# A change to a kernel

A Trainium2 kernel in Tile. Each change is traced through the code before it is run; then its result is given, and at the end why.

## The inputs

From the reference program:

~~~python
kernel_name = 'mk_xattn_ffn_d2_seqx_r4_0a30f8'
~~~

The reference program's inputs, by name, type and shape:

~~~text
x: float32 [16, 112, 256]
ctx_1024: float32 [16, 375, 256]
mask_BxS_bk1: bool [16, 112]
L0_xattn_Wq: float32 [256, 1024]
L0_xattn_Wk: float32 [256, 1024]
L0_xattn_Wv: float32 [256, 1024]
L0_xattn_Wo: float32 [1024, 256]
L0_xattn_bo: float32 [256]
L0_ffn_gate_w: float32 [2, 256]
L0_ffn_w1: float32 [2, 256, 1024]
L0_ffn_b1: float32 [2, 1024]
L0_ffn_w2: float32 [2, 1024, 256]
L0_ffn_b2: float32 [2, 256]
L0_ffn_sw1: float32 [256, 1024]
L0_ffn_sb1: float32 [1024]
L0_ffn_sw2: float32 [1024, 256]
L0_ffn_sb2: float32 [256]
L1_ffn_weight_int8: int8 [256, 256]
L1_ffn_weight_scale: float32 [256, 1]
L1_ffn_bias: float32 [256]
~~~

## The kernel

This version passes the check below.

~~~python
from contextlib import ExitStack
import concourse.bass as bass
import concourse.tile as tile
from concourse import bass_isa, mybir
from concourse._compat import with_exitstack
from concourse.masks import make_identity
F32 = mybir.dt.float32
I32 = mybir.dt.int32
BF16 = mybir.dt.bfloat16
I8 = mybir.dt.int8
U8 = mybir.dt.uint8
AF = mybir.ActivationFunctionType
ALU = mybir.AluOpType
AX = mybir.AxisListType
PSUM = bass.MemoryType.PSUM
P = 128
B, S, D = 16, 112, 256
SK = 375
KC, NKC = 125, 3
H, DH = 16, 64
INNER = H * DH
HID = 1024
DC = D // P
MC = INNER // P
FC = HID // P
GB = 2
NG = B // GB
GT = GB * S
EPS_LN = 1e-5
EPS_Q = 1e-5
NEG_BIG = 1e9
QSCALE = DH ** -0.5
ESCALE = D ** -0.5
ROUND = 1.5 * 2.0**23
UN = 4
UD = INNER // UN
WARM = 4
RSQRT_SEED = 0x5F3759DF
@with_exitstack
def tile_kernel(
    ctx: ExitStack,
    tc: tile.TileContext,
    x,
    ctx_in,
    mask_t,
    wq,
    wk,
    wv,
    wo,
    bo,
    gate_wt,
    w1,
    b1_t,
    w2,
    b2_t,
    sw1,
    sb1_t,
    sw2,
    sb2_t,
    wi8_t,
    wscale,
    bias,
    out,
):
    nc = tc.nc
    ctx.enter_context(tc.manual_schedule())
    wpool = ctx.enter_context(tc.tile_pool(name="weights", bufs=1))
    const = ctx.enter_context(tc.tile_pool(name="const", bufs=1))
    ctxp = ctx.enter_context(tc.tile_pool(name="ctx", bufs=6))
    tmp = ctx.enter_context(tc.tile_pool(name="tmp", bufs=2))
    small = ctx.enter_context(tc.tile_pool(name="small", bufs=4))
    first_att = ExitStack()
    awpool = first_att.enter_context(tc.tile_pool(name="att_weights", bufs=1))
    act = first_att.enter_context(tc.tile_pool(name="act", bufs=2))
    ps_sc = ctx.enter_context(tc.tile_pool(name="ps_sc", bufs=2, space=PSUM))
    ps_pp = ctx.enter_context(tc.tile_pool(name="ps_pp", bufs=1, space=PSUM))
    ps_pa = ctx.enter_context(tc.tile_pool(name="ps_pa", bufs=1, space=PSUM))
    ps_gen = ctx.enter_context(tc.tile_pool(name="ps_gen", bufs=2, space=PSUM))
    def gen(name):
        return ps_gen.tile([P, 512], F32, tag="gen", name=name)
    def turned(name):
        return ps_pp.tile([P, 512], F32, tag="pp", name=name)
    xall = const.tile([S, B, D], F32, tag="x", name="x")
    xs = [xall[:, b, :] for b in range(B)]
    ctx_nat = {}
    def load_ctx(b, again=False):
        t = ctxp.tile([KC, NKC, D], F32, tag="ctx_nat", name=f"ctx{b}_{int(again)}", bufs=3)
        nc.sync.dma_start(out=t, in_=ctx_in[b].rearrange("(c p) d -> p c d", p=KC))
        ctx_nat[b] = t
    def weight(src, name, dma, parts=1, pool=wpool):
        rows, cols = src.shape
        t = pool.tile([P, rows // P, cols], F32, tag=name, name=name)
        view = src.rearrange("(c p) n -> p c n", p=P)
        step = cols // parts
        for i in range(parts):
            sl = slice(i * step, (i + 1) * step)
            dma.dma_start(out=t[:, :, sl], in_=view[:, :, sl])
        return t
    t = ctxp.tile([KC, NKC, D], F32, tag="ctx_nat", name="ctx0_0", bufs=3)
    view = ctx_in[0].rearrange("(c p) d -> p c d", p=KC)
    nc.scalar.dma_start(out=t[:S], in_=view[:S])
    nc.sync.dma_start(out=xall[:, 0:2, :], in_=x[0:2].rearrange("b s d -> s b d"))
    nc.sync.dma_start(out=t[S:], in_=view[S:])
    ctx_nat[0] = t
    ones = const.tile([1, P], F32, tag="ones", name="ones")
    nc.vector.memset(ones, 1.0)
    nc.scalar.activation(ones[:, 0:1], ones[:, 1:2], AF.Identity)
    first_w = {
        n: awpool.tile([P, DC, INNER], F32, tag=n, name=n) for n in ("wk", "wq", "wv")
    }
    for k in range(UN):
        sl = slice(k * UD, (k + 1) * UD)
        for n, src, dma in (("wk", wk, nc.sync), ("wq", wq, nc.scalar), ("wv", wv, nc.sync)):
            dma.dma_start(
                out=first_w[n][:, :, sl], in_=src.rearrange("(c p) n -> p c n", p=P)[:, :, sl]
            )
        if k == 1:
            load_ctx(1)
    wk_sb, wq_sb, wv_sb = (first_w[n] for n in ("wk", "wq", "wv"))
    nc.sync.dma_start(out=xall[:, 2:4, :], in_=x[2:4].rearrange("b s d -> s b d"))
    wo_sb = weight(wo, "wo", nc.sync, 1, awpool)
    nc.sync.dma_start(out=xall[:, 4:, :], in_=x[4:].rearrange("b s d -> s b d"))
    sw1_sb = weight(sw1, "sw1", nc.sync)
    sw2_sb = weight(sw2, "sw2", nc.sync)
    w1_sb = [None, None]
    w2_sb = [None, None]
    for e in (1, 0):
        w1_sb[e] = weight(w1[e], f"w1_{e}", nc.sync)
        w2_sb[e] = weight(w2[e], f"w2_{e}", nc.sync)
    idle = tmp.tile([P, SK], F32, tag="e", name="idle", bufs=2)
    nc.vector.memset(idle, 0.0)
    pi = gen("pi")
    for _ in range(WARM):
        nc.tensor.matmul(pi[:, :SK], idle[:, :P], idle, start=True, stop=True)
    ident = const.tile([P, P], F32, tag="ident", name="ident")
    make_identity(nc, ident)
    def row_to_all(src, name):
        t = const.tile([S, D], F32, tag=name, name=name)
        nc.gpsimd.dma_start(out=t, in_=src.partition_broadcast(S))
        return t
    def small_const(src, name, dtype=F32):
        t = const.tile(list(src.shape), dtype, tag=name, name=name)
        nc.gpsimd.dma_start(out=t, in_=src)
        return t
    bo_bc = row_to_all(bo, "bo")
    gw_sb = small_const(gate_wt, "gate")
    b1_sb = small_const(b1_t, "b1")
    sb1_sb = small_const(sb1_t, "sb1")
    b2_sb = small_const(b2_t, "b2")
    sb2_sb = small_const(sb2_t, "sb2")
    mask_sb = small_const(mask_t, "mask", I32)
    ws_bc = row_to_all(wscale, "wscale")
    bias_bc = row_to_all(bias, "bias")
    wi8_sb = tmp.tile([P, DC, D // 4], I32, tag="m1", name="wi8")
    nc.gpsimd.dma_start(out=wi8_sb, in_=wi8_t.rearrange("(c p) n -> p c n", p=P))
    b2sum = const.tile([P, DC], F32, tag="b2sum", name="b2sum")
    negb = const.tile([S, B], F32, tag="negb", name="negb")
    wi_sb = const.tile([P, DC, D], BF16, tag="wi", name="wi")
    def late_constants():
        nc.vector.tensor_tensor(b2sum, b2_sb[:, 0, :], b2_sb[:, 1, :], ALU.add)
        nc.vector.tensor_tensor(b2sum, b2sum, sb2_sb, ALU.add)
        nc.vector.tensor_scalar(negb, mask_sb.bitcast(U8), 1.0, NEG_BIG, ALU.subtract, ALU.mult)
        nc.vector.tensor_copy(wi_sb, wi8_sb.bitcast(I8))
    def rsqrt(v, n, name):
        y = small.tile([S, n], F32, tag=f"rs_y{n}", name=f"y_{name}")
        t = small.tile([S, n], F32, tag=f"rs_t{n}", name=f"t_{name}")
        nc.vector.tensor_scalar(
            y.bitcast(I32), v.bitcast(I32), 1, None, ALU.logical_shift_right
        )
        nc.vector.tensor_scalar(
            y.bitcast(I32), y.bitcast(I32), -1.0, float(RSQRT_SEED), ALU.mult, ALU.add
        )
        w = small.tile([S, n], F32, tag=f"rs_w{n}", name=f"w_{name}")
        nc.vector.tensor_scalar(w, v, -0.5, None, ALU.mult)
        for _ in range(3):
            if n == 1:
                nc.vector.scalar_tensor_tensor(t, y, w, y, ALU.mult, ALU.mult)
            else:
                nc.vector.tensor_tensor(t, y, y, ALU.mult)
                nc.vector.tensor_tensor(t, t, w, ALU.mult)
            nc.vector.scalar_tensor_tensor(y, t, 1.5, y, ALU.add, ALU.mult)
        return y
    def stats(bs, name):
        n = len(bs)
        mv = small.tile([S, n, 2], F32, tag=f"mv{n}", name=f"mv_{name}")
        for i, b in enumerate(bs):
            st = small.tile([S, 6], F32, tag="bn", name=f"bn_{name}_{i}")
            nc.vector.bn_stats(st, xs[b])
            nc.vector.bn_aggr(mv[:, i, :], st)
        v = small.tile([S, n], F32, tag=f"var{n}", name=f"var_{name}")
        nc.vector.tensor_scalar(v, mv[:, :, 1], EPS_LN, None, ALU.add)
        return mv, rsqrt(v, n, name)
    def normalize(b, mv, rstd, i, name):
        xn = tmp.tile([S, D], F32, tag="xn", name=f"xn_{name}_{b}", bufs=4)
        nc.vector.tensor_scalar(
            xn, xs[b], mv[:, i, 0:1], rstd[:, i : i + 1], ALU.subtract, ALU.mult
        )
        return xn
    def transposed(dst, src, name):
        pt = gen(f"pt_{name}")
        for c in range(DC):
            nc.tensor.transpose(
                pt[:, c * S : (c + 1) * S], src[:, c * P : (c + 1) * P], ident[:S, :S]
            )
        nc.scalar.copy(dst, pt[:, : DC * S].rearrange("p (c s) -> p c s", c=DC))
    ctxT, kT, vv, qT, xT0 = {}, {}, {}, {}, {}
    def ctxT_part(b, dc):
        if dc == 0:
            ctxT[b] = ctxp.tile([P, DC, SK], F32, tag="ctxT", name=f"ctxT{b}")
        pt = gen(f"pc_{b}_{dc}")
        for c in range(NKC):
            nc.tensor.transpose(
                pt[:, c * KC : (c + 1) * KC],
                ctx_nat[b][:, c, dc * P : (dc + 1) * P],
                ident[:KC, :KC],
            )
        if b == 0:
            nc.scalar.copy(ctxT[b][:, dc, :], pt[:, :SK])
        else:
            nc.vector.tensor_copy(ctxT[b][:, dc, :], pt[:, :SK])
    def make_kT(b, m):
        pk = gen(f"pk_{b}_{m}")
        for dc in range(DC):
            nc.tensor.matmul(
                pk[:, :SK],
                wk_sb[:, dc, m * P : (m + 1) * P],
                ctxT[b][:, dc, :],
                start=(dc == 0),
                stop=(dc == DC - 1),
            )
        t = act.tile([P, SK], F32, tag="kT", name=f"kT_{b}_{m}", bufs=4)
        nc.scalar.copy(t, pk[:, :SK])
        kT[b, m] = t
    def make_v(b, k, cs):
        if cs[0] == 0:
            vv[b, k] = act.tile([KC, NKC, UD], F32, tag="v", name=f"v_{b}_{k}", bufs=2)
        pv = gen(f"pv_{b}_{k}_{cs[0]}")
        for n, c in enumerate(cs):
            for dc in range(DC):
                nc.tensor.matmul(
                    pv[:KC, n * UD : (n + 1) * UD],
                    ctxT[b][:, dc, c * KC : (c + 1) * KC],
                    wv_sb[:, dc, k * UD : (k + 1) * UD],
                    start=(dc == 0),
                    stop=(dc == DC - 1),
                )
        n = len(cs)
        nc.vector.tensor_copy(
            vv[b, k][:, cs[0] : cs[0] + n, :],
            pv[:KC, : n * UD].rearrange("p (c n) -> p c n", c=n),
        )
    norm0 = {}
    def q_norm(g):
        bs = range(g * GB, (g + 1) * GB)
        mv, rstd = stats(bs, f"l0_{g}")
        norm0[g] = [normalize(b, mv, rstd, i, "l0") for i, b in enumerate(bs)]
        for b in bs:
            nc.gpsimd.tensor_tensor(xs[b], xs[b], bo_bc, ALU.add)
    def q_turn(g, i):
        if i == 0:
            xT0[g] = act.tile([P, DC, GT], F32, tag="xT0", name=f"xT0_{g}", bufs=1)
        transposed(xT0[g][:, :, i * S : (i + 1) * S], norm0[g][i], f"x0_{g}_{i}")
    def make_q(g, m):
        pq = gen(f"pq_{g}_{m}")
        for dc in range(DC):
            nc.tensor.matmul(
                pq[:, :GT],
                wq_sb[:, dc, m * P : (m + 1) * P],
                xT0[g][:, dc, :],
                start=(dc == 0),
                stop=(dc == DC - 1),
            )
        t = act.tile([P, GT], F32, tag="qT", name=f"qT_{g}_{m}", bufs=MC + 2)
        if m % 2:
            nc.vector.tensor_scalar(t, pq[:, :GT], QSCALE, None, ALU.mult)
        else:
            nc.scalar.mul(t, pq[:, :GT], QSCALE)
        qT[g, m] = t
    probs, pTs, oT = {}, {}, {}
    soft = {}
    def scores(u):
        b, k = divmod(u, UN)
        g, i = divmod(b, GB)
        for j2 in range(2):
            m = 2 * k + j2
            sc = ps_sc.tile([P, 2, 512], F32, tag="sc", name=f"sc_{b}_{m}")
            for j in range(2):
                r = slice(j * DH, (j + 1) * DH)
                nc.tensor.matmul(
                    sc[:S, j, :SK],
                    qT[g, m][r, i * S : (i + 1) * S],
                    kT[b, m][r, :],
                    start=True,
                    stop=True,
                )
            nmax = small.tile([S, 2], F32, tag="nmax", name=f"nmax_{b}_{m}")
            nc.vector.tensor_reduce(nmax, sc[:S, :, :SK], AX.X, ALU.max, negate=True)
            soft[u, j2] = (sc, nmax)
        probs[u] = []
    def exps(u, j2):
        sc, nmax = soft.pop((u, j2))
        den = small.tile([S, 2], F32, tag="den", name=f"den_{u}_{j2}")
        for j in range(2):
            p = act.tile([S, SK], F32, tag="p", name=f"p_{u}_{j2}_{j}", bufs=8)
            nc.scalar.activation(
                p, sc[:S, j, :SK], AF.Exp, bias=nmax[:, j : j + 1], accum_out=den[:, j : j + 1]
            )
            probs[u].append(p)
        soft[u, j2] = den
    def divide(u, j2):
        den = soft.pop((u, j2))
        rden = small.tile([S, 2], F32, tag="rden", name=f"rden_{u}_{j2}")
        nc.vector.reciprocal(rden, den)
        for j in range(2):
            p = probs[u][2 * j2 + j]
            nc.gpsimd.tensor_scalar(p, p, rden[:, j : j + 1], None, ALU.mult)
    def probs_T(p, name, on_act, pool, tag, bufs):
        pt = turned(f"pp_{name}")
        for c in range(NKC):
            nc.tensor.transpose(
                pt[:KC, c * S : (c + 1) * S], p[:, c * KC : (c + 1) * KC], ident[:S, :S]
            )
        t = pool.tile([KC, NKC * S], F32, tag=tag, name=f"pT_{name}", bufs=bufs)
        if on_act:
            nc.scalar.copy(t, pt[:KC, : NKC * S])
        else:
            nc.vector.tensor_copy(t, pt[:KC, : NKC * S])
        return t
    def unit_T(u, h):
        b, k = divmod(u, UN)
        pTs[u, h] = probs_T(probs[u][h], f"{b}_{k}_{h}", h >= 2, act, "pT", 8)
    def weighted(u):
        b, k = divmod(u, UN)
        if k == 0:
            oT[b] = act.tile([P, MC, S], F32, tag="oT", name=f"oT_{b}")
        pa = ps_pa.tile([P, 512], F32, tag="pa", name=f"pa_{b}_{k}")
        for j2 in range(2):
            for c in range(NKC):
                for j in range(2):
                    h = 2 * j2 + j
                    nc.tensor.matmul(
                        pa[j * DH : (j + 1) * DH, j2 * S : (j2 + 1) * S],
                        vv[b, k][:, c, h * DH : (h + 1) * DH],
                        pTs[u, h][:, c * S : (c + 1) * S],
                        start=(c == 0),
                        stop=(c == NKC - 1),
                    )
        nc.vector.tensor_copy(
            oT[b][:, 2 * k : 2 * k + 2, :],
            pa[:, : 2 * S].rearrange("p (c s) -> p c s", c=2),
        )
    ffn_in, norm1 = {}, {}
    def attention_out(b):
        po = gen(f"po_{b}")
        for m in range(MC):
            nc.tensor.matmul(
                po[:S, :D], oT[b][:, m, :], wo_sb[:, m, :], start=(m == 0), stop=(m == MC - 1)
            )
        nc.vector.tensor_tensor(xs[b], po[:S, :D], xs[b], ALU.add)
        mv, rstd = stats([b], f"l1_{b}")
        norm1[b] = normalize(b, mv, rstd, 0, "l1")
    def ffn_turn(b):
        g, i = divmod(b, GB)
        if i == 0:
            ffn_in[g] = [
                tmp.tile([P, DC, GT], F32, tag=f"ffn_x{k}", name=f"ffn_x{k}_{g}") for k in range(2)
            ]
        xT, m1T = ffn_in[g]
        sl = slice(i * S, (i + 1) * S)
        xn = norm1[b]
        transposed(xT[:, :, sl], xn, f"x1_{b}")
    def gate(b):
        g, i = divmod(b, GB)
        xT, m1T = ffn_in[g]
        sl = slice(i * S, (i + 1) * S)
        xn = norm1[b]
        pg = gen(f"pg_{b}")
        for dc in range(DC):
            nc.tensor.matmul(
                pg[:S, :2], xT[:, dc, sl], gw_sb[:, dc, :], start=(dc == 0), stop=(dc == DC - 1)
            )
        gs = small.tile([S, 2], F32, tag="gs", name=f"gs_{b}")
        nc.vector.tensor_copy(gs, pg[:S, :2])
        second = small.tile([S, 1], F32, tag="second", name=f"second_{b}")
        nc.vector.tensor_tensor(second, gs[:, 1:2], gs[:, 0:1], ALU.is_gt)
        m1 = tmp.tile([S, D], F32, tag="m1", name=f"m1_{b}")
        nc.gpsimd.tensor_scalar(m1, xn, second, None, ALU.mult)
        norm1[b] = m1
    def ffn_turn_masked(b):
        g, i = divmod(b, GB)
        transposed(ffn_in[g][1][:, :, i * S : (i + 1) * S], norm1[b], f"m1_{b}")
    class Experts:
        def __init__(self, g):
            self.g, self.n, self.before = g, 0, None
            self.acc = None
            xT, m1T = ffn_in[g]
            self.steps = []
            for k, (src, wa, ba, wb) in enumerate(
                (
                    (xT, sw1_sb, sb1_sb, sw2_sb),
                    (m1T, w1_sb[1], b1_sb[:, 1, :], w2_sb[1]),
                    (xT, w1_sb[0], b1_sb[:, 0, :], w2_sb[0]),
                )
            ):
                self.steps += [(k, f, src, wa, ba, wb) for f in range(FC)]
        def second_layer(self, n, hT):
            _, f, _, _, _, wb = self.steps[n]
            for dc in range(DC):
                nc.tensor.matmul(
                    self.acc[:, dc, :GT],
                    wb[:, f, dc * P : (dc + 1) * P],
                    hT,
                    start=(n == 0),
                    stop=(n == len(self.steps) - 1),
                )
        def run(self, count):
            g = self.g
            if self.acc is None:
                self.acc = ps_sc.tile([P, 2, 512], F32, tag="sc", name=f"acc_{g}")
            for _ in range(count):
                n = self.n
                if n == len(self.steps):
                    return
                k, f, src, wa, ba, wb = self.steps[n]
                if k == 2 and f == 0:
                    xT, m1T = ffn_in[g]
                    nc.gpsimd.tensor_tensor(xT, xT, m1T, ALU.subtract)
                ph = gen(f"ph_{g}_{n}")
                for dc in range(DC):
                    nc.tensor.matmul(
                        ph[:, :GT],
                        wa[:, dc, f * P : (f + 1) * P],
                        src[:, dc, :],
                        start=(dc == 0),
                        stop=(dc == DC - 1),
                    )
                hT = tmp.tile([P, GT], F32, tag="hT", name=f"hT_{g}_{n}", bufs=3)
                if n % 2:
                    nc.vector.tensor_scalar(hT, ph[:, :GT], ba[:, f : f + 1], 0.0, ALU.add, ALU.max)
                else:
                    nc.scalar.activation(hT, ph[:, :GT], AF.Relu, bias=ba[:, f : f + 1])
                if self.before is not None:
                    self.second_layer(n - 1, self.before)
                self.before = hT
                self.n += 1
        def end(self):
            g = self.g
            self.second_layer(len(self.steps) - 1, self.before)
            yT = []
            for dc in range(DC):
                t = tmp.tile([P, GT], F32, tag="yT", name=f"yT_{g}_{dc}")
                nc.scalar.activation(t, self.acc[:, dc, :GT], AF.Identity, bias=b2sum[:, dc : dc + 1])
                yT.append(t)
            self.yT = yT
        def add(self):
            g, yT = self.g, self.yT
            for i in range(GB):
                b = g * GB + i
                py = gen(f"py_{b}")
                for dc in range(DC):
                    nc.tensor.transpose(
                        py[:S, dc * P : (dc + 1) * P], yT[dc][:, i * S : (i + 1) * S], ident
                    )
                nc.vector.tensor_tensor(xs[b], py[:S, :D], xs[b], ALU.add)
            mv, rstd = stats(range(g * GB, (g + 1) * GB), f"l2_{g}")
            for i in range(GB):
                norm2[g * GB + i] = normalize(g * GB + i, mv, rstd, i, "l2")
    norm2, xT2, es, rdens, aT = {}, {}, {}, {}, {}
    def second_1(b):
        xT2[b] = tmp.tile([P, DC, S], F32, tag="xT2", name=f"xT2_{b}")
        transposed(xT2[b], norm2[b], f"x2_{b}")
    def second_2(b):
        pe = gen(f"pe_{b}")
        for dc in range(DC):
            nc.tensor.matmul(
                pe[:S, :SK], xT2[b][:, dc, :], ctxT[b][:, dc, :], start=(dc == 0), stop=(dc == DC - 1)
            )
        e = tmp.tile([S, SK], F32, tag="e", name=f"e_{b}", bufs=2)
        nc.vector.tensor_scalar(e, pe[:S, :SK], ESCALE, negb[:, b : b + 1], ALU.mult, ALU.add)
        nmax = small.tile([S, 1], F32, tag="nmax2", name=f"nmax2_{b}")
        nc.vector.tensor_reduce(nmax, e, AX.X, ALU.max, negate=True)
        den = small.tile([S, 1], F32, tag="den2", name=f"den2_{b}")
        nc.scalar.activation(e, e, AF.Exp, bias=nmax, accum_out=den)
        rdens[b] = den
        es[b] = e
    def second_3(b):
        aT[b] = probs_T(es[b], f"l2_{b}", b % 2 == 0, tmp, "aT", 2)
    def second_4(b):
        pa = gen(f"pa2_{b}")
        for c in range(NKC):
            nc.tensor.matmul(
                pa[:S, :D],
                aT[b][:, c * S : (c + 1) * S],
                ctx_nat[b][:, c, :],
                start=(c == 0),
                stop=(c == NKC - 1),
            )
        rden = small.tile([S, 1], F32, tag="rden2", name=f"rden2_{b}")
        nc.vector.reciprocal(rden, rdens[b])
        nc.vector.scalar_tensor_tensor(xs[b], pa[:S, :D], rden, xs[b], ALU.mult, ALU.add)
    amax = const.tile([S, B], F32, tag="amax", name="amax")
    x3T = []
    def third(bs):
        mv, rstd = stats(bs, f"l3_{bs[0]}")
        rows = [normalize(b, mv, rstd, i, "l3") for i, b in enumerate(bs[:2])]
        for i, b in enumerate(bs):
            xn = rows[i]
            transposed(x3T[0][:, b, :, :], xn, f"x3_{b}")
            nc.vector.tensor_reduce(
                amax[:, b : b + 1], xn, AX.X, ALU.max, apply_absolute_value=True
            )
            nc.gpsimd.tensor_tensor(xs[b], xs[b], bias_bc, ALU.add)
            if i + 2 < len(bs):
                rows.append(normalize(bs[i + 2], mv, rstd, i + 2, "l3"))
    NU = B * UN
    extra = [[] for _ in range(NU + 8)]
    middle = [[] for _ in range(NU + 8)]
    def at(u, f, *a):
        extra[u].append((f, a))
    def mid(u, f, *a):
        middle[u].append((f, a))
    for b in range(B):
        u0 = b * UN
        if b + 1 < B:
            at(u0, ctxT_part, b + 1, 0)
            at(u0 + 1, ctxT_part, b + 1, 1)
        if b + 2 < B:
            at(u0 + 2, load_ctx, b + 2)
        at(u0 + UN + 1, attention_out, b)
        mid(u0 + UN + 2, ffn_turn, b)
        at(u0 + UN + 2, gate, b)
        mid(u0 + UN + 3, ffn_turn_masked, b)
    GU = GB * UN
    for g in range(NG - 1):
        at(g * GU + 2, q_norm, g + 1)
        for i in range(GB):
            mid(g * GU + 4, q_turn, g + 1, i)
        for k in range(UN):
            for m in (2 * k, 2 * k + 1):
                at((g + 1) * GU - UN + k, make_q, g + 1, m)
    for k in range(1, UN):
        for m in (2 * k, 2 * k + 1):
            mid(k - 1, make_q, 0, m)
    at(1, late_constants)
    experts = {}
    def block(g):
        experts[g] = Experts(g)
        experts[g].run(len(experts[g].steps))
        experts[g].end()
    def experts_add(g):
        experts[g].add()
    for g in range(NG - 2):
        u = (g + 1) * GU + UN - 1
        at(u, block, g)
        for i in range(GB):
            at(u, load_ctx, g * GB + i, True)
        mid(u + 1, experts_add, g)
        for i in range(GB):
            b = g * GB + i
            mid(u + 2 + i, second_1, b)
            at(u + 2 + i, second_2, b)
            mid(u + 3 + i, second_3, b)
            at(u + 3 + i, second_4, b)
    q_norm(0)
    for dc in range(DC):
        ctxT_part(0, dc)
    make_kT(0, 0)
    make_kT(0, 1)
    for i in range(GB):
        q_turn(0, i)
    for m in range(2):
        make_q(0, m)
    blocks = {(g + 1) * GU + UN - 1 for g in range(NG - 2)}
    def unit(u, work=None):
        nb, nk = divmod(u + 1, UN)
        vb, vk = divmod(u - 1, UN)
        has_s = u < NU
        has_k = u + 1 < NU
        has_p = 0 <= u - 1 < NU
        has_w = u >= 2 and u - 2 < NU
        after_block = u - 1 in blocks
        if has_w and after_block:
            weighted(u - 2)
        if has_s:
            scores(u)
            exps(u, 0)
            exps(u, 1)
        if has_w and not after_block:
            weighted(u - 2)
        if has_k:
            make_kT(nb, 2 * nk)
        if has_p:
            unit_T(u - 1, 0)
        if has_s:
            divide(u, 0)
        if has_p:
            make_v(vb, vk, (0, 1))
            unit_T(u - 1, 1)
        if has_s:
            divide(u, 1)
        for f, a in middle[u]:
            f(*a)
        if work:
            work()
        if has_k:
            make_kT(nb, 2 * nk + 1)
        if has_p:
            unit_T(u - 1, 2)
            make_v(vb, vk, (2,))
        if has_p and u in blocks:
            unit_T(u - 1, 3)
        for f, a in extra[u]:
            f(*a)
        if has_p and u not in blocks:
            unit_T(u - 1, 3)
    g6, g7 = NG - 2, NG - 1
    for i in range(GB):
        at(NU - 3, load_ctx, g6 * GB + i, True)
    for u in range(NU):
        unit(u)
    first = Experts(g6)
    for u in range(NU, NU + UN):
        unit(u, lambda: first.run(3))
        first.run(3)
    first.end()
    for i in range(GB):
        load_ctx(g7 * GB + i, True)
    first_att.close()
    fin = ctx.enter_context(tc.tile_pool(name="final", bufs=1))
    x3T.append(fin.tile([P, B, DC, S], F32, tag="x3T", name="x3T"))
    last = Experts(g7)
    b0 = g6 * GB
    early = list(range(0, B - 2 * GB))
    work = [
        lambda: third(early[0:4]),
        lambda: (third(early[4:8]), second_1(b0)),
        lambda: (second_2(b0), second_1(b0 + 1)),
        lambda: (second_2(b0 + 1), third(early[8:12])),
        lambda: (second_3(b0), second_3(b0 + 1)),
        lambda: (second_4(b0), second_4(b0 + 1)),
        lambda: third([b0, b0 + 1]),
    ]
    for n in range(8):
        last.run(3)
        if n == 0:
            first.add()
        if n < len(work):
            work[n]()
    last.end()
    last.add()
    b1 = g7 * GB
    for f in (second_1, second_2, second_3, second_4):
        for i in range(GB):
            f(b1 + i)
    third([b1, b1 + 1])
    amax1 = const.tile([S, 1], F32, tag="amax1", name="amax1")
    nc.vector.tensor_reduce(amax1, amax, AX.X, ALU.max)
    pm = gen("pm")
    nc.tensor.transpose(pm[:1, :S], amax1, ident[:S, :S])
    top = const.tile([1, 1], F32, tag="top", name="top")
    nc.vector.tensor_reduce(top, pm[:1, :S], AX.X, ALU.max)
    pb = gen("pb")
    nc.tensor.matmul(pb[:, :1], ones, top, start=True, stop=True)
    xscale = const.tile([P, 1], F32, tag="xscale", name="xscale")
    nc.vector.tensor_scalar(xscale, pb[:, :1], 1.0 / 127.0, EPS_Q, ALU.mult, ALU.max)
    rscale = const.tile([P, 1], F32, tag="rscale", name="rscale")
    nc.vector.reciprocal(rscale, xscale)
    wsx = fin.tile([S, 2, D], F32, tag="wsx", name="wsx")
    for j in range(2):
        nc.gpsimd.tensor_scalar(wsx[:, j, :], ws_bc, xscale[:S, :], None, ALU.mult)
    pfs = {}
    def quantized(pair):
        t = x3T[0][:, 2 * pair : 2 * pair + 2, :, :]
        nc.vector.tensor_scalar(t, t, rscale, 127.0, ALU.mult, ALU.min)
        nc.vector.tensor_scalar(t, t, -128.0, ROUND, ALU.max, ALU.add)
        xi = fin.tile([P, 2, DC, S], BF16, tag="xi", name=f"xi_{pair}", bufs=3)
        nc.scalar.add(xi, t, -ROUND)
        pf = gen(f"pf_{pair}")
        for j in range(2):
            for c in range(DC):
                nc.tensor.matmul(
                    pf[:S, j * D : (j + 1) * D],
                    xi[:, j, c, :],
                    wi_sb[:, c, :],
                    start=(c == 0),
                    stop=(c == DC - 1),
                )
        pfs[pair] = pf
    def stored(pair):
        y = fin.tile([S, 2, D], F32, tag="y", name=f"y_{pair}", bufs=3)
        nc.vector.tensor_tensor(
            y, pfs[pair][:S, : 2 * D].rearrange("p (j d) -> p j d", j=2), wsx, ALU.mult
        )
        nc.gpsimd.tensor_tensor(y, y, xall[:, 2 * pair : 2 * pair + 2, :], ALU.add)
        nc.sync.dma_start(
            out=out[2 * pair : 2 * pair + 2].rearrange("b s d -> s b d"), in_=y
        )
    for pair in range(B // 2 + 1):
        if pair < B // 2:
            quantized(pair)
        if pair > 0:
            stored(pair - 1)
def kernel(**inputs):
    import numpy as np
    import concourse.bacc as bacc
    from concourse.bass_utils import run_bass_kernel_spmd
    def columns(a, lead):
        a = a.reshape(*lead, -1, P)
        return np.moveaxis(a, -1, 0)
    a = {k: np.asarray(v) for k, v in inputs.items()}
    laid = {
        "x": a["x"],
        "ctx": a["ctx_1024"],
        "mask_t": a["mask_BxS_bk1"].T,
        "wq": a["L0_xattn_Wq"],
        "wk": a["L0_xattn_Wk"],
        "wv": a["L0_xattn_Wv"],
        "wo": a["L0_xattn_Wo"],
        "bo": a["L0_xattn_bo"],
        "gate_wt": columns(a["L0_ffn_gate_w"], (2,)).transpose(0, 2, 1),
        "w1": a["L0_ffn_w1"],
        "b1_t": columns(a["L0_ffn_b1"], (2,)),
        "w2": a["L0_ffn_w2"],
        "b2_t": columns(a["L0_ffn_b2"], (2,)),
        "sw1": a["L0_ffn_sw1"],
        "sb1_t": columns(a["L0_ffn_sb1"], ()),
        "sw2": a["L0_ffn_sw2"],
        "sb2_t": columns(a["L0_ffn_sb2"], ()),
        "wi8_t": a["L1_ffn_weight_int8"].T,
        "wscale": a["L1_ffn_weight_scale"].reshape(-1),
        "bias": a["L1_ffn_bias"],
    }
    nc = bacc.Bacc("TRN2", target_bir_lowering=False, num_devices=1)
    arrays, args = {}, []
    for name, v in laid.items():
        v = np.ascontiguousarray(v)
        if v.dtype.itemsize == 1:
            v = v.view(np.int32)
        arrays[f"in_{name}"] = v
        args.append(
            nc.dram_tensor(f"in_{name}", v.shape, mybir.dt.from_np(v.dtype), kind="ExternalInput").ap()
        )
    out = nc.dram_tensor("out_0", (B, S, D), F32, kind="ExternalOutput").ap()
    with tile.TileContext(nc) as tc:
        tile_kernel(tc, *args, out)
    r = run_bass_kernel_spmd(nc, [arrays], core_ids=[0])
    return r.results[0]["out_0"]
~~~

## The check

Each version is built for the chip and then run in the instruction-level simulator with its race detector on. The run must end, and the outputs must be finite and agree with the reference within bounds. A version can fail by a data race, a semaphore race, a deadlock, NaN or inf, wrong values, a read of memory that it has not written, or a refusal by the build. The simulator fills memory that was never written with NaN and refuses most reads of bytes that still belong to an earlier tile. Tile gives a tile its slot at its first write; tiles of one tag take their slots in the order in which the code first writes them, while other ready work may be reordered; a deadlock over slots is found when the kernel is built.

## Change 1, to the kernel above

~~~diff
--- before.py
+++ after.py
@@ -1,3 +1,4 @@
+from collections import deque
 from contextlib import ExitStack
 import concourse.bass as bass
 import concourse.tile as tile
@@ -74,8 +75,7 @@
     act = first_att.enter_context(tc.tile_pool(name="act", bufs=2))
     ps_sc = ctx.enter_context(tc.tile_pool(name="ps_sc", bufs=2, space=PSUM))
     ps_pp = ctx.enter_context(tc.tile_pool(name="ps_pp", bufs=1, space=PSUM))
-    ps_pa = ctx.enter_context(tc.tile_pool(name="ps_pa", bufs=1, space=PSUM))
-    ps_gen = ctx.enter_context(tc.tile_pool(name="ps_gen", bufs=2, space=PSUM))
+    ps_gen = ctx.enter_context(tc.tile_pool(name="ps_gen", bufs=3, space=PSUM))
     def gen(name):
         return ps_gen.tile([P, 512], F32, tag="gen", name=name)
     def turned(name):
@@ -161,41 +161,70 @@
         nc.vector.tensor_tensor(b2sum, b2sum, sb2_sb, ALU.add)
         nc.vector.tensor_scalar(negb, mask_sb.bitcast(U8), 1.0, NEG_BIG, ALU.subtract, ALU.mult)
         nc.vector.tensor_copy(wi_sb, wi8_sb.bitcast(I8))
-    def rsqrt(v, n, name):
-        y = small.tile([S, n], F32, tag=f"rs_y{n}", name=f"y_{name}")
+    waiting = deque()
+    def pump(count):
+        while waiting and count:
+            waiting.popleft()()
+            count -= 1
+    def later(f):
+        waiting.append(f)
+    def finish(key):
+        while key in open_chains:
+            waiting.popleft()()
+    open_chains = set()
+    def chain(key, steps):
+        open_chains.add(key)
+        steps = list(steps)
+        for f in steps[:-1]:
+            later(f)
+        def end():
+            steps[-1]()
+            open_chains.discard(key)
+        later(end)
+    def rsqrt(v, y, n, name):
         t = small.tile([S, n], F32, tag=f"rs_t{n}", name=f"t_{name}")
-        nc.vector.tensor_scalar(
-            y.bitcast(I32), v.bitcast(I32), 1, None, ALU.logical_shift_right
-        )
-        nc.vector.tensor_scalar(
-            y.bitcast(I32), y.bitcast(I32), -1.0, float(RSQRT_SEED), ALU.mult, ALU.add
-        )
         w = small.tile([S, n], F32, tag=f"rs_w{n}", name=f"w_{name}")
-        nc.vector.tensor_scalar(w, v, -0.5, None, ALU.mult)
+        steps = [
+            lambda: nc.vector.tensor_scalar(
+                y.bitcast(I32), v.bitcast(I32), 1, None, ALU.logical_shift_right
+            ),
+            lambda: nc.vector.tensor_scalar(
+                y.bitcast(I32), y.bitcast(I32), -1.0, float(RSQRT_SEED), ALU.mult, ALU.add
+            ),
+            lambda: nc.vector.tensor_scalar(w, v, -0.5, None, ALU.mult),
+        ]
         for _ in range(3):
             if n == 1:
-                nc.vector.scalar_tensor_tensor(t, y, w, y, ALU.mult, ALU.mult)
+                steps.append(lambda: nc.vector.scalar_tensor_tensor(t, y, w, y, ALU.mult, ALU.mult))
             else:
-                nc.vector.tensor_tensor(t, y, y, ALU.mult)
-                nc.vector.tensor_tensor(t, t, w, ALU.mult)
-            nc.vector.scalar_tensor_tensor(y, t, 1.5, y, ALU.add, ALU.mult)
-        return y
-    def stats(bs, name):
+                steps.append(lambda: nc.vector.tensor_tensor(t, y, y, ALU.mult))
+                steps.append(lambda: nc.vector.tensor_tensor(t, t, w, ALU.mult))
+            steps.append(
+                lambda: nc.vector.scalar_tensor_tensor(y, t, 1.5, y, ALU.add, ALU.mult)
+            )
+        return steps
+    normed = {}
+    def norm(bs, name):
         n = len(bs)
-        mv = small.tile([S, n, 2], F32, tag=f"mv{n}", name=f"mv_{name}")
+        mv = small.tile([S, n, 2], F32, tag=f"mv{n}", name=f"mv_{name}_{bs[0]}")
+        v = small.tile([S, n], F32, tag=f"var{n}", name=f"var_{name}_{bs[0]}")
+        y = small.tile([S, n], F32, tag=f"rs_y{n}", name=f"y_{name}_{bs[0]}")
+        steps = []
         for i, b in enumerate(bs):
-            st = small.tile([S, 6], F32, tag="bn", name=f"bn_{name}_{i}")
-            nc.vector.bn_stats(st, xs[b])
-            nc.vector.bn_aggr(mv[:, i, :], st)
-        v = small.tile([S, n], F32, tag=f"var{n}", name=f"var_{name}")
-        nc.vector.tensor_scalar(v, mv[:, :, 1], EPS_LN, None, ALU.add)
-        return mv, rsqrt(v, n, name)
-    def normalize(b, mv, rstd, i, name):
-        xn = tmp.tile([S, D], F32, tag="xn", name=f"xn_{name}_{b}", bufs=4)
-        nc.vector.tensor_scalar(
-            xn, xs[b], mv[:, i, 0:1], rstd[:, i : i + 1], ALU.subtract, ALU.mult
+            st = small.tile([S, 6], F32, tag="bn", name=f"bn_{name}_{b}")
+            steps.append(lambda st=st, b=b: nc.vector.bn_stats(st, xs[b]))
+            steps.append(lambda st=st, i=i: nc.vector.bn_aggr(mv[:, i, :], st))
+        steps.append(
+            lambda: nc.vector.tensor_scalar(v, mv[:, :, 1], EPS_LN, None, ALU.add)
         )
-        return xn
+        steps += rsqrt(v, y, n, f"{name}_{bs[0]}")
+        def rows(b, i):
+            xn = tmp.tile([S, D], F32, tag="xn", name=f"xn_{name}_{b}", bufs=4)
+            nc.vector.tensor_scalar(
+                xn, xs[b], mv[:, i, 0:1], y[:, i : i + 1], ALU.subtract, ALU.mult
+            )
+            normed[name, b] = xn
+        return steps + [lambda b=b, i=i: rows(b, i) for i, b in enumerate(bs)]
     def transposed(dst, src, name):
         pt = gen(f"pt_{name}")
         for c in range(DC):
@@ -218,7 +247,7 @@
             nc.scalar.copy(ctxT[b][:, dc, :], pt[:, :SK])
         else:
             nc.vector.tensor_copy(ctxT[b][:, dc, :], pt[:, :SK])
-    def make_kT(b, m):
+    def make_kT(b, m, on_act):
         pk = gen(f"pk_{b}_{m}")
         for dc in range(DC):
             nc.tensor.matmul(
@@ -229,7 +258,10 @@
                 stop=(dc == DC - 1),
             )
         t = act.tile([P, SK], F32, tag="kT", name=f"kT_{b}_{m}", bufs=4)
-        nc.scalar.copy(t, pk[:, :SK])
+        if on_act:
+            nc.scalar.copy(t, pk[:, :SK])
+        else:
+            nc.vector.tensor_copy(t, pk[:, :SK])
         kT[b, m] = t
     def make_v(b, k, cs):
         if cs[0] == 0:
@@ -249,17 +281,22 @@
             vv[b, k][:, cs[0] : cs[0] + n, :],
             pv[:KC, : n * UD].rearrange("p (c n) -> p c n", c=n),
         )
-    norm0 = {}
-    def q_norm(g):
-        bs = range(g * GB, (g + 1) * GB)
-        mv, rstd = stats(bs, f"l0_{g}")
-        norm0[g] = [normalize(b, mv, rstd, i, "l0") for i, b in enumerate(bs)]
-        for b in bs:
-            nc.gpsimd.tensor_tensor(xs[b], xs[b], bo_bc, ALU.add)
+    def q_norm(g, at_once=False):
+        bs = list(range(g * GB, (g + 1) * GB))
+        steps = norm(bs, "l0")
+        steps.append(
+            lambda: [nc.gpsimd.tensor_tensor(xs[b], xs[b], bo_bc, ALU.add) for b in bs]
+        )
+        chain(("l0", g), steps)
+        if at_once:
+            finish(("l0", g))
     def q_turn(g, i):
+        finish(("l0", g))
         if i == 0:
             xT0[g] = act.tile([P, DC, GT], F32, tag="xT0", name=f"xT0_{g}", bufs=1)
-        transposed(xT0[g][:, :, i * S : (i + 1) * S], norm0[g][i], f"x0_{g}_{i}")
+        transposed(
+            xT0[g][:, :, i * S : (i + 1) * S], normed["l0", g * GB + i], f"x0_{g}_{i}"
+        )
     def make_q(g, m):
         pq = gen(f"pq_{g}_{m}")
         for dc in range(DC):
@@ -328,12 +365,12 @@
         return t
     def unit_T(u, h):
         b, k = divmod(u, UN)
-        pTs[u, h] = probs_T(probs[u][h], f"{b}_{k}_{h}", h >= 2, act, "pT", 8)
+        pTs[u, h] = probs_T(probs[u][h], f"{b}_{k}_{h}", h >= 1, act, "pT", 8)
     def weighted(u):
         b, k = divmod(u, UN)
         if k == 0:
             oT[b] = act.tile([P, MC, S], F32, tag="oT", name=f"oT_{b}")
-        pa = ps_pa.tile([P, 512], F32, tag="pa", name=f"pa_{b}_{k}")
+        pa = gen(f"pa_{b}_{k}")
         for j2 in range(2):
             for c in range(NKC):
                 for j in range(2):
@@ -349,7 +386,7 @@
             oT[b][:, 2 * k : 2 * k + 2, :],
             pa[:, : 2 * S].rearrange("p (c s) -> p c s", c=2),
         )
-    ffn_in, norm1 = {}, {}
+    ffn_in, masked = {}, {}
     def attention_out(b):
         po = gen(f"po_{b}")
         for m in range(MC):
@@ -357,23 +394,19 @@
                 po[:S, :D], oT[b][:, m, :], wo_sb[:, m, :], start=(m == 0), stop=(m == MC - 1)
             )
         nc.vector.tensor_tensor(xs[b], po[:S, :D], xs[b], ALU.add)
-        mv, rstd = stats([b], f"l1_{b}")
-        norm1[b] = normalize(b, mv, rstd, 0, "l1")
+        chain(("l1", b), norm([b], "l1"))
     def ffn_turn(b):
         g, i = divmod(b, GB)
         if i == 0:
             ffn_in[g] = [
                 tmp.tile([P, DC, GT], F32, tag=f"ffn_x{k}", name=f"ffn_x{k}_{g}") for k in range(2)
             ]
-        xT, m1T = ffn_in[g]
-        sl = slice(i * S, (i + 1) * S)
-        xn = norm1[b]
-        transposed(xT[:, :, sl], xn, f"x1_{b}")
+        finish(("l1", b))
+        transposed(ffn_in[g][0][:, :, i * S : (i + 1) * S], normed["l1", b], f"x1_{b}")
     def gate(b):
         g, i = divmod(b, GB)
         xT, m1T = ffn_in[g]
         sl = slice(i * S, (i + 1) * S)
-        xn = norm1[b]
         pg = gen(f"pg_{b}")
         for dc in range(DC):
             nc.tensor.matmul(
@@ -384,11 +417,11 @@
         second = small.tile([S, 1], F32, tag="second", name=f"second_{b}")
         nc.vector.tensor_tensor(second, gs[:, 1:2], gs[:, 0:1], ALU.is_gt)
         m1 = tmp.tile([S, D], F32, tag="m1", name=f"m1_{b}")
-        nc.gpsimd.tensor_scalar(m1, xn, second, None, ALU.mult)
-        norm1[b] = m1
+        nc.gpsimd.tensor_scalar(m1, normed["l1", b], second, None, ALU.mult)
+        masked[b] = m1
     def ffn_turn_masked(b):
         g, i = divmod(b, GB)
-        transposed(ffn_in[g][1][:, :, i * S : (i + 1) * S], norm1[b], f"m1_{b}")
+        transposed(ffn_in[g][1][:, :, i * S : (i + 1) * S], masked[b], f"m1_{b}")
     class Experts:
         def __init__(self, g):
             self.g, self.n, self.before = g, 0, None
@@ -439,6 +472,7 @@
                     nc.vector.tensor_scalar(hT, ph[:, :GT], ba[:, f : f + 1], 0.0, ALU.add, ALU.max)
                 else:
                     nc.scalar.activation(hT, ph[:, :GT], AF.Relu, bias=ba[:, f : f + 1])
+                pump(1 + n % 2)
                 if self.before is not None:
                     self.second_layer(n - 1, self.before)
                 self.before = hT
@@ -462,13 +496,13 @@
                         py[:S, dc * P : (dc + 1) * P], yT[dc][:, i * S : (i + 1) * S], ident
                     )
                 nc.vector.tensor_tensor(xs[b], py[:S, :D], xs[b], ALU.add)
-            mv, rstd = stats(range(g * GB, (g + 1) * GB), f"l2_{g}")
             for i in range(GB):
-                norm2[g * GB + i] = normalize(g * GB + i, mv, rstd, i, "l2")
-    norm2, xT2, es, rdens, aT = {}, {}, {}, {}, {}
+                chain(("l2", g * GB + i), norm([g * GB + i], "l2"))
+    xT2, es, rdens, aT = {}, {}, {}, {}
     def second_1(b):
         xT2[b] = tmp.tile([P, DC, S], F32, tag="xT2", name=f"xT2_{b}")
-        transposed(xT2[b], norm2[b], f"x2_{b}")
+        finish(("l2", b))
+        transposed(xT2[b], normed["l2", b], f"x2_{b}")
     def second_2(b):
         pe = gen(f"pe_{b}")
         for dc in range(DC):
@@ -500,18 +534,17 @@
         nc.vector.scalar_tensor_tensor(xs[b], pa[:S, :D], rden, xs[b], ALU.mult, ALU.add)
     amax = const.tile([S, B], F32, tag="amax", name="amax")
     x3T = []
+    def third_norm(bs):
+        chain(("l3", bs[0]), norm(bs, "l3"))
     def third(bs):
-        mv, rstd = stats(bs, f"l3_{bs[0]}")
-        rows = [normalize(b, mv, rstd, i, "l3") for i, b in enumerate(bs[:2])]
-        for i, b in enumerate(bs):
-            xn = rows[i]
-            transposed(x3T[0][:, b, :, :], xn, f"x3_{b}")
+        finish(("l3", bs[0]))
+        for b in bs:
+            transposed(x3T[0][:, b, :, :], normed["l3", b], f"x3_{b}")
+        for b in bs:
             nc.vector.tensor_reduce(
-                amax[:, b : b + 1], xn, AX.X, ALU.max, apply_absolute_value=True
+                amax[:, b : b + 1], normed["l3", b], AX.X, ALU.max, apply_absolute_value=True
             )
             nc.gpsimd.tensor_tensor(xs[b], xs[b], bias_bc, ALU.add)
-            if i + 2 < len(bs):
-                rows.append(normalize(bs[i + 2], mv, rstd, i + 2, "l3"))
     NU = B * UN
     extra = [[] for _ in range(NU + 8)]
     middle = [[] for _ in range(NU + 8)]
@@ -527,9 +560,10 @@
         if b + 2 < B:
             at(u0 + 2, load_ctx, b + 2)
         at(u0 + UN + 1, attention_out, b)
-        mid(u0 + UN + 2, ffn_turn, b)
-        at(u0 + UN + 2, gate, b)
-        mid(u0 + UN + 3, ffn_turn_masked, b)
+        at(u0 + UN + 2, ffn_turn, b)
+        mid(u0 + UN + 3, gate, b)
+        if b % GB < GB - 1:
+            at(u0 + UN + 3, ffn_turn_masked, b)
     GU = GB * UN
     for g in range(NG - 1):
         at(g * GU + 2, q_norm, g + 1)
@@ -545,6 +579,8 @@
     experts = {}
     def block(g):
         experts[g] = Experts(g)
+        experts[g].run(4)
+        ffn_turn_masked(g * GB + GB - 1)
         experts[g].run(len(experts[g].steps))
         experts[g].end()
     def experts_add(g):
@@ -561,11 +597,11 @@
             at(u + 2 + i, second_2, b)
             mid(u + 3 + i, second_3, b)
             at(u + 3 + i, second_4, b)
-    q_norm(0)
+    q_norm(0, True)
     for dc in range(DC):
         ctxT_part(0, dc)
-    make_kT(0, 0)
-    make_kT(0, 1)
+    make_kT(0, 0, True)
+    make_kT(0, 1, True)
     for i in range(GB):
         q_turn(0, i)
     for m in range(2):
@@ -587,30 +623,36 @@
             exps(u, 1)
         if has_w and not after_block:
             weighted(u - 2)
+        pump(2)
         if has_k:
-            make_kT(nb, 2 * nk)
+            make_kT(nb, 2 * nk, False)
         if has_p:
             unit_T(u - 1, 0)
         if has_s:
             divide(u, 0)
+        pump(2)
         if has_p:
             make_v(vb, vk, (0, 1))
             unit_T(u - 1, 1)
+        pump(3)
+        for f, a in middle[u]:
+            f(*a)
         if has_s:
             divide(u, 1)
-        for f, a in middle[u]:
-            f(*a)
         if work:
             work()
+        pump(3)
         if has_k:
-            make_kT(nb, 2 * nk + 1)
+            make_kT(nb, 2 * nk + 1, True)
         if has_p:
             unit_T(u - 1, 2)
             make_v(vb, vk, (2,))
+        pump(3)
         if has_p and u in blocks:
             unit_T(u - 1, 3)
         for f, a in extra[u]:
             f(*a)
+            pump(1)
         if has_p and u not in blocks:
             unit_T(u - 1, 3)
     g6, g7 = NG - 2, NG - 1
@@ -619,6 +661,8 @@
     for u in range(NU):
         unit(u)
     first = Experts(g6)
+    first.run(2)
+    ffn_turn_masked(g6 * GB + GB - 1)
     for u in range(NU, NU + UN):
         unit(u, lambda: first.run(3))
         first.run(3)
@@ -629,29 +673,37 @@
     fin = ctx.enter_context(tc.tile_pool(name="final", bufs=1))
     x3T.append(fin.tile([P, B, DC, S], F32, tag="x3T", name="x3T"))
     last = Experts(g7)
-    b0 = g6 * GB
-    early = list(range(0, B - 2 * GB))
+    last.run(1)
+    first.add()
+    last.run(3)
+    ffn_turn_masked(B - 1)
+    b0, b1 = g6 * GB, g7 * GB
+    early = [list(range(2 * i, 2 * i + 2)) for i in range((B - 2 * GB) // 2)]
     work = [
-        lambda: third(early[0:4]),
-        lambda: (third(early[4:8]), second_1(b0)),
+        lambda: (second_1(b0), third_norm(early[0])),
         lambda: (second_2(b0), second_1(b0 + 1)),
-        lambda: (second_2(b0 + 1), third(early[8:12])),
-        lambda: (second_3(b0), second_3(b0 + 1)),
-        lambda: (second_4(b0), second_4(b0 + 1)),
-        lambda: third([b0, b0 + 1]),
+        lambda: (third(early[0]), third_norm(early[1])),
+        lambda: (second_3(b0), second_2(b0 + 1)),
+        lambda: (third(early[1]), second_4(b0), third_norm(early[2])),
+        lambda: second_3(b0 + 1),
+        lambda: (third(early[2]), second_4(b0 + 1), third_norm(early[3])),
+        lambda: (third(early[3]), third_norm([b0, b0 + 1])),
+        lambda: third_norm(early[4]),
+        lambda: (third([b0, b0 + 1]), third_norm(early[5])),
+        lambda: third(early[4]),
+        lambda: third(early[5]),
     ]
-    for n in range(8):
-        last.run(3)
-        if n == 0:
-            first.add()
-        if n < len(work):
-            work[n]()
+    for f in work:
+        last.run(2 if f is not work[0] else 1)
+        f()
+    last.run(len(last.steps))
     last.end()
     last.add()
-    b1 = g7 * GB
+    pump(len(waiting))
     for f in (second_1, second_2, second_3, second_4):
         for i in range(GB):
             f(b1 + i)
+    third_norm([b1, b1 + 1])
     third([b1, b1 + 1])
     amax1 = const.tile([S, 1], F32, tag="amax1", name="amax1")
     nc.vector.tensor_reduce(amax1, amax, AX.X, ALU.max)
~~~

### Trace

1. The hunks, in order.
 - Import of `deque`.
 - PSUM pools: `ps_pa` (tag `pa`) goes, and `ps_gen` rises from 2 to 3 buffers.
 - `rsqrt`, `stats` and `normalize` become step lists from `norm`, queued by `chain`, run by `pump` and `finish`. Tags `mv`, `var`, `rs_y`, `rs_t`, `rs_w`, `bn`, `xn` are touched.
 - `make_kT` takes `on_act`; `unit_T` uses ACT for h >= 1; `weighted` takes its bank from `gen`.
 - `q_norm`, `q_turn`, `attention_out`, `ffn_turn`, `gate`, `Experts.add`, `second_1` and `third` use `chain`/`finish`, `normed`, `masked`.
 - `ffn_turn` and `gate` each move half a unit later; `ffn_turn_masked` for odd b moves into `block` or the tail.
 - `unit` gains pumps, and `middle` runs before `divide(u, 1)`.
 - The tail is reordered, and l3 normalizes in pairs.

2. PSUM space. Before: sc 2 x 2 banks, pp 1, pa 1, gen 2, which is 8. After: 4 + 1 + 3 = 8. It fits exactly.

3. Does `pa` inside a `gen` bank break accumulation? For one `j2`, the groups j=0 and j=1 write partitions 0-63 and 64-127 and are open together. The Trainium skill's PSUM page has `start` clear bits per bank and 32-partition quadrant, so these two are independent. The j2=1 group starts only after the j2=0 group has stopped, and clearing bits leaves data alone. Nothing else writes that bank until `nc.vector.tensor_copy(oT[b]...)` has read it, because a rotated tile waits for its release. Every `gen` tile's evacuation is written before three more are opened. The longest holder is `pfs[pair]`: `quantized(pair)` precedes `stored(pair - 1)`, so two are live against three slots.

4. Closures. The steps in `norm` bind `st=st, b=b, i=i`, and `rsqrt` closes over per-call `y, t, w, v`. The loop `for _ in range(3)` captures nothing that changes. `rows` receives `b` and `i` as defaults. In `q_norm` the lambda closes over that call's `bs`. `finish` names `open_chains`, assigned later in the function but before any call. No read of `norm0`, `norm1`, `norm2`, `stats` or `normalize` is left. No late binding goes wrong.

5. Can the queued steps touch small tiles out of order? `norm` calls `small.tile` at queue time, but `chain` appends its steps at once to one FIFO, so first writes follow the same order and two chains never interleave. At most one chain is in mid-flight, against 4 buffers per tag. `finish` pops until its key is discarded; a key is open only while its `end` is queued, so `popleft` cannot meet an empty queue.

6. The `xn` ring of 4, period p, units 8p+r.
 - r=1 extra: `attention_out(2p-1)` queues l1. r=2 extra: `ffn_turn` finishes it and transposes it, then `q_norm(p+1)` queues two l0 rows. r=3 middle: `gate(2p-1)` reads l1 last.
 - r=4 middle: `q_turn` reads both l0 rows, then `experts_add(p-1)` queues two l2 rows. `second_1` reads them at r=5 and r=6 middle.
 - r=5 extra: l1(2p), transposed at r=6 extra and read by `gate` at r=7 middle.
 - Write order: l1(2p-1), l0, l0, l2, l2, l1(2p).
 
 Does a write precede in code the last read of the tile four back? The second l2 row reuses l1(2p-1), last read at r=3. The first l2 row reuses the previous period's even l1, read at 8p-1. l1(2p) reuses the first l0 row, read at r=4. The next l1 reuses the second l0 row. The next l0 pair reuses the l2 rows, read by r=6. Every release is earlier in code, so no slot cycle forms.

7. Values: does any deferred norm see a changed `xs[b]`? The l0 chain ends with the `bo_bc` addition, after its rows, and `q_turn` closes it before `attention_out` of that block. l1 closes in `ffn_turn`, before `Experts.add`. l2 closes in `second_1`, before `second_4` adds. All hold by code order, and Tile orders the accesses from it.

8. FFN inputs. `gate` reads `xT` at r=3 middle after `ffn_turn` at r=2 extra, and before `block` at r=3 extra. In `block`, `run(4)` covers n=0..3, shared expert on `xT` only. `ffn_turn_masked` for the odd row then completes `m1T` ahead of n=8, its first reader, and of the subtraction at n=16. The even half was written at extra 8p-1. `masked` tiles use two `m1` slots: m1(13) is written at unit 59, m1(14) at 63, and m1(15) at 67 needs one of the two slots free: m1(14)'s transpose is at extra 63, and m1(13)'s is issued after unit 63. Both are earlier in code. `wi8`, in the same tag, is read at unit 1, while the first `gate` comes at unit 7.

9. Counts for `first`: 2 + 4 x 6 = 26 against 24 steps, and `run` returns at `n == len(self.steps)`. `acc_6` takes an `sc` slot after the exponentials of u=63, when no `scores` remain. `yT_6` stays live until `first.add()`, before `last.end()` rewrites that tag.

10. Tail. `last.run(1)`, `first.add()`, `last.run(3)` reach n=4, then `ffn_turn_masked(15)`, whose `masked[15]` came at unit 67. The loop gives 1 + 11 x 2, past 24 and capped. `xn` writes: l2 12, l2 13, l3 (0,1), (2,3), (4,5), (6,7), (12,13), (8,9), (10,11).
 - (0,1) reuse l1 14 and 15, last read at 63 and 67.
 - (2,3) are queued in work[2], after `second_1` of 12 and 13.
 - (4,5) are queued after `third(early[0])`; (6,7) after `third(early[1])`; (12,13) after `third(early[2])`.
 - (8,9) are queued in work[8], after `third(early[3])`; (10,11) in work[9], after `third([b0, b0 + 1])`.
 
 Could a pump write a row too soon? A row cannot be pumped before it is queued, and each queue point follows the release it needs.

11. Is l3 of 12 and 13 taken from final `xs`? `second_4(12)` is in work[4], `second_4(13)` in work[6], `third_norm([b0, b0 + 1])` in work[7]. For 14 and 15, `pump(len(waiting))` drains l2, the four `second` stages run, and `third_norm` follows. All 16 `amax` columns are written: 0..11, 12-13, 14-15.

12. Other rings in the tail. `e` and `aT` have two slots: `second_2(12)`, `second_3(12)`, `second_2(13)`, `second_4(12)`, `second_3(13)` never hold a third. The reload of `ctx_nat` for 15 waits for `second_4(12)`, later in code but on PE; the reload is on the sync queue, and that work needs no later sync DMA.

13. Engine legality. The DVE copy in `make_kT` reads one PSUM operand and writes fp32 SBUF; ACT copies in `unit_T` likewise. GpSimd operands remain in SBUF. Two-input DVE steps start at partition 0, so the Vector page's quadrant hang has no case. Moving `middle` before `divide(u, 1)` touches none of that unit's `p` tiles.

14. Weighing. No fault was found. The riskiest access is the second l2 `xn` row reusing the slot of odd l1, whose last reader `gate` was moved later; `mid(u0 + UN + 3, gate, b)` puts it at r=3, ahead of `experts_add` at r=4. The forecast is a pass, with residual doubt over the pool rotations.

Verdict before the run: it passes the check (chance of passing: 89 in 100).

### Result

The version passed the check. It also gave the right result on a Trainium2 chip.

## Why change 1 passed

A near version read memory that it had not written, or went out of bounds:

~~~text
RuntimeError: Attempt to read data for sbuf tensor ffn_x1_6_7969 (id: 1607) accessed memory that's potentially conflicting with
  - ffn_x1_4_5611 (line 402, id: 1135)
~~~

From that version to this one:

~~~diff
--- before.py
+++ after.py
@@ -663,4 +663,5 @@
     first = Experts(g6)
     first.run(2)
+    ffn_turn_masked(g6 * GB + GB - 1)
     for u in range(NU, NU + UN):
         unit(u, lambda: first.run(3))
~~~

The easiest break is the masked FFN input of an odd batch, because its transpose left the per-unit schedule: `if b % GB < GB - 1:` keeps only even batches there. Groups 0 to 5 get the odd half inside `block`. Group 6 has no `block`, so batch 13 depends on `ffn_turn_masked(g6 * GB + GB - 1)`.

In the passing version `gate(13)` makes `masked[13]` in unit 59. After unit 63, `first.run(2)` issues steps 0 and 1, which read only `xT`; then the added line writes columns 112 to 223 of `ffn_x1_6`. Unit 64 issues steps 2 to 7, and step 8, the first with `m1T`, comes in unit 65.

The near version differs by that one call. Batch 12 still fills columns 0 to 111, but the matmuls read `src[:, dc, :]`, all 224. Tag `ffn_x1` has two slots, so group 6 reuses group 4's, and the unwritten half still holds its bytes. The message names exactly that pair: a read of `ffn_x1_6_7969` that conflicts with `ffn_x1_4_5611`. The reader is likely the step-8 matmul, as the message names no instruction. The deciding rule, that most reads of an earlier tile's bytes are refused, comes from the stated check, and the message shows it for this read.

The trace in hindsight. The forecast was right. Step 8 came closest: it set the odd transpose against its first reader at n=8 for `block`, and noted that batch 13's transpose is "issued after unit 63". It did not carry the n=8 comparison to group 6; step 9 counts 2 + 4 x 6 = 26 but not where step 8 falls, which is unit 65. Step 14 instead ranked an `xn` slot as riskiest, and the near run shows the FFN half as a real dependence.

The pass settles the doubt over pool rotations in the simulator; the separate chip run gave the right result.

To carry over. When a change moves a partial tile write out of a common schedule into per-case call sites, list every group, the tail ones too, and check that each half is written before the first instruction that reads the whole tile.
